# A change to a kernel

A Trainium2 kernel in raw Bass. Each change is traced through the code before it is run; then its result is given, and at the end why.

## The inputs

From the reference program:

~~~python
kernel_name = 'mk_seq_preln_d1_jaxref_r4_d8db09'
~~~

The reference program's inputs, by name, type and shape:

~~~text
L0_attn_x: float32 [8, 1024, 512]
L0_attn_W_to_kv: float32 [128, 512]
L0_attn_W_compress: float32 [64, 128]
L0_attn_ln_gamma: float32 [64]
L0_attn_ln_beta: float32 [64]
L0_attn_W_q_comp: float32 [64, 64]
L0_attn_W_kv_comp: float32 [128, 64]
L0_attn_W_comp2lat: float32 [128, 64]
L0_attn_W_out_res: float32 [512, 128]
L0_attn_b_out_res: float32 [512]
L0_ffn_W1: float32 [2048, 512]
L0_ffn_W2: float32 [512, 2048]
L0_ffn_W3: float32 [2048, 512]
~~~

## The kernel

This version passes the check below. Parts that the changes do not touch are left out, as marked.

~~~python
from collections import namedtuple
from contextlib import ExitStack
import numpy as np
import concourse.bass as bass
from concourse import mybir
F32 = mybir.dt.float32
F32R = mybir.dt.float32r
F16 = mybir.dt.float16
BF16 = mybir.dt.bfloat16
I32 = mybir.dt.int32
ALU = mybir.AluOpType
ACT = mybir.ActivationFunctionType
AX = mybir.AxisListType
NC = 16
NS = 8
NH = 16
NK = NS * NH
EPS = 1e-5
WTK, WCT, WQ, WK, WV, WCL, WOR, GB, BIAS, NSM = 0, 512, 576, 640, 704, 832, 896, 1408, 1410, 1922
HAD, IDN, IDD, MSK, ONE, NCST = 0, 128, 256, 320, 576, 577
SJ = (8, 9, 10, 11, 12, 13, 14, 15, 0, 1, 2, 3, 4, 5, 6, 7)
Tile = namedtuple("Tile", "S T O P E high low PT oh ol")
WFORM = (0, 4, 5, 1, 2, 6, 3)
XPLACE = ((0, 0), (0, 0), (0, 0), (0, 1), (1, 0), (1, 1), (0, 1))
ODD = 42
TILE0 = 19
NSLOT = 57
def slots(s, f):
    z = f - (4 if s == 0 else 3)
    return [(c, z - ODD * c) for c in range(2) if 0 <= z - ODD * c < NSLOT]
SCALE_AT = dict(zip((1, 5, 12, 20, 26, 32, 38, 44, 58, 62, 68, 76, 83, 92), range(2, NH)))
SPLIT_AT = {9 + i: i for i in range(16)}
SPLIT_END = {9 + 4 * i + 4: i for i in range(4)}
SUMS_AT = 6
def one(a):
    return a + 1
def tile_no(a, t):
    return 4 * a + t + 1
def group_no(a, t, g):
    return 12 * (a // 2) + 4 * (a % 2) + t * (1 + a % 2) + g + 1
def groups(a):
    return 1 + a % 2
def pt_no(a, t):
    return 32 * (tile_no(a, t) - 8)
def tile_slot(a, t):
    return TILE0 + (6 + 2 * (a % 2)) * t
def end_slot(a):
    return tile_slot(a, 3) + 7
def gu_no(k, i):
    return 7 * k + i + 1
def xf_no(s, i):
    return 7 * s + ((0, 2, 4, 1, 3, 5, 6)[i] if s == 0 else i) + 1
def xload_no(s, i):
    return 32 * ((3, 2, 2)[i % 3] * (s - 1) + i // 3 + 1)
def d_no(q, t):
    return 8 * q + t + 1
class Waits:
    def __init__(self, engine):
        self.engine, self.known = engine, {}
    def wait_ge(self, sem, value):
        if self.known.get(sem, 0) < value:
            self.engine.wait_ge(sem, value)
            self.known[sem] = value
class Steps:
    def __init__(self, waits, sem):
        self.waits, self.sem, self.n = waits, sem, 0
    def mark(self, instruction):
        instruction.then_inc(self.sem, 1)
        self.n += 1
        return self.n
    def after(self, n):
        self.waits.wait_ge(self.sem, n)
def build_kernel(nc, x, xT, w13, w13t, w2, small, cst, tab, wscr, w2scr, w2tmp, out):
    with ExitStack() as ctx:
        def sb(name, shape, dt):
            return ctx.enter_context(nc.sbuf_tensor(name, shape, dt))
        class S:
            pass
        def sem(name):
            return ctx.enter_context(nc.semaphore(name))
        H = sb("H", [128, 2, 4, 2, 1024], F16)
        W2S = sb("W2S", [128, 2, 4, 2, 512], F16)
        WS = sb("WS", [128, 2, 2, 7, 256], F16)
        XF = sb("XF", [128, 2, 7, 1024], F16)
        XS = sb("XS", [128, 2, 4, 512], F32)
        ring = sb("ring", [128, 16, 512], F32)
        WX = sb("WX", [128, 2048], F32)
        RAW = sb("RAW", [128, 4, 256], F32)
        sc = sb("sc", [128, 256], F32)
        SH = sb("SH", [128, 2, 512], F32)
        p5 = sb("p5", [128, 512], F32)
        tabs = sb("tabs", [128, 1024], F32)
        Q = sb("Q", [128, 512], F32R)
        Kh = sb("Kh", [128, 1024], F32R)
        Kl = sb("Kl", [128, 1024], F32R)
        V = sb("V", [128, 8, 128], F16)
        xraw = sb("xraw", [128, 2, 512], F32)
        xs = sb("xs", [128, 512], F32)
        PB = sb("PB", [128, 1024], F32)
        Ph = sb("Ph", [128, 1024], F16)
        Pl = sb("Pl", [128, 1024], F16)
        PT = sb("PT", [128, 2, 1024], F16)
# ... lines 103 to 118 left out
        XY = ctx.enter_context(nc.psum_tensor("XY", [128, 1024], F32))
        PF = ctx.enter_context(nc.psum_tensor("PF", [128, 4, 512], F32))
        PD = ctx.enter_context(nc.psum_tensor("PD", [128, 2, 512], F32))
        X, Y = XY[:, 0:512], XY[:, 512:1024]
        X16, Y16 = X.bitcast(F16), Y.bitcast(F16)
        WF = WX[:, 0:1792].rearrange("p (f c) -> p f c", f=7)
        dg = WX[:, 1792:2048]
        VT = Q
        G, U = PD[:, 0, :], PD[:, 1, :]
# ... lines 128 to 141 left out
        W2R = [b[:, o:o + 4096].bitcast(F32) for b in (other, w2s) for o in (0, 4096)]
        span = [slice(0, 128), slice(128, 384), slice(384, 768)]
        E0 = [PB[:, s] for s in span] + [hd]
        H0 = [Ph[:, s] for s in span] + [s16[:, 0:512]]
        L0 = [Pl[:, s] for s in span] + [s16[:, 512:1024]]
        PF01, PF23 = (PF[:, i:i + 2, :].rearrange("p a b -> p (a b)") for i in (0, 2))
        def own(a, t):
            o = ((oh, ol), (oh2, ol2))[t % 2]
            if a == 0:
                b = PF[:, t, :]
                return Tile(b, b, b[:, 0:128], b, E0[t], H0[t], L0[t], (PT[:, t % 2, :],), o[0], o[1])
            b = (XY[:, :], PF01, PF23, XY[:, :])[t]
            e, h, l, pt = ((PB2, Ph2, Pl2, PT2), (PB[:, :], Ph[:, :], Pl[:, :], PT))[t % 2]
            u, v = (512, 0) if t == 2 else (0, 512)
            return Tile(b, b[:, v:v + 512], b[:, u:u + 128], b[:, v:v + 512], e, h, l, (pt[:, 0, :], pt[:, 1, :]), o[0], o[1])
        def before(t):
            return (0, group_no(0, 3, 0), group_no(1, 0, 1), group_no(1, 1, 1))[t]
        def col1(a, t, i):
            c = (64, 192)[a] + 4 * t + i
            return st[:, c:c + 1]
        def work(a):
            b = PB2 if a == 1 else PB
            return b[:, 0:256], b[:, 256:512], b[:, 512:1024]
        def lat(a, i):
            return banks(a)[1].rearrange("p (t c) -> p t c", t=4)[:, :, 64 * i:64 * i + 64]
        def banks(a):
            return (PF[:, 0, :], PF[:, 1, :]) if a == 0 else (X, Y)
        had, idn, ones = cs[:, HAD:HAD + 128], cs[:, IDN:IDN + 128], cs[:, ONE:ONE + 1]
        idd, msk = cs[:, IDD:IDD + 64], cs[:, MSK:MSK + 128]
        gam, bet = wsm[:, GB:GB + 1], wsm[:, GB + 1:GB + 2]
        def colt(T, i):
            c = 64 + 8 * (T % 2) + i
            return st[:, c:c + 1]
        def xsrc(a, k):
            if a == 1:
                return XS[:, 1, k, :]
            return SH[:, k - 2, :] if a == 0 and k >= 2 else xraw[:, k % 2, :]
        def xparts(a, k):
            if a == 1 and k % 2:
                return Mh[:, :], Ml[:, :]
            b = slice(0, 512) if a % 2 == 0 and k % 2 == 0 else slice(512, 1024)
            return Kh[:, b], Kl[:, b]
        def home(a, t):
            return t + (4 + a // 2 % 2 * 8 if a % 2 else (0, 8, 16)[a // 2 % 3])
        def tenant(a):
            return a // 2 // (2 if a % 2 else 3)
        def xrow(a, t):
            r = home(a, t)
            return ring[:, r, :] if r < 16 else WX[:, t * 512:(t + 1) * 512]
        def xquarter(s, half, k):
            if s == 0:
                return XS[:, half, 2 * k:2 * k + 2, :].rearrange("p f (t c) -> p f t c", t=4)
            return XS[:, half, :, k * 256:(k + 1) * 256]
        def xblock(s, i):
            return xquarter(s, *XPLACE[i])
        def xpart(s, i, m):
            if s == 0:
                return XF[:, m, i, :].rearrange("p (t f c) -> p f t c", t=4, f=2)
            return staging(i, m).rearrange("p (t c) -> p t c", t=4)
        def staging(i, m):
            return ((Ph[:, :], Pl[:, :]), (PT[:, 0, :], PT[:, 1, :]),
                    tuple(PB[:, h * 512:(h + 1) * 512].bitcast(F16) for h in range(2)))[i % 3][m]
        def parts_taken(a, t):
            return (d_PT, pt_no(a, t) - 32) if pt_no(a, t) > 32 else (p_tr, group_no(1, 3, 1))
        def cuts(w):
            return [(s, min(w, s + 512)) for s in range(0, w, 512)]
        d_small, d_cst, d_tab, d_had = sem("d_small"), sem("d_cst"), sem("d_tab"), sem("d_had")
        d_tmp, d_w2v = sem("d_tmp"), [sem(f"d_w2v{i}") for i in range(2)]
        d_w2 = [sem(f"d_w2{q}") for q in range(4)]
        d_x = [sem(f"d_x{r}") for r in range(20)]
        d_xT = [sem(f"d_xT{k}") for k in range(8)]
        d_n = [sem(f"d_n{h}") for h in range(7)]
        d_raw, d_PT = sem("d_raw"), sem("d_PT")
        d_XF = [sem(f"d_XF{i}") for i in range(3)]
# ... lines 216 to 221 left out
        p_gu, p_d = sem("p_gu"), sem("p_d")
        a_xh, a_wc, a_id, a_cT, a_c0, a_wph = sem("a_xh"), sem("a_wc"), sem("a_id"), sem("a_cT"), sem("a_c0"), sem("a_wph")
        a_nm, a_VT, a_kh, a_k2, a_qh, a_m = sem("a_nm"), sem("a_VT"), sem("a_kh"), sem("a_k2"), sem("a_qh"), sem("a_m")
        a_ex, a_ph, a_PT, a_ol, a_xn = sem("a_ex"), sem("a_ph"), sem("a_PT"), sem("a_ol"), sem("a_xn")
        a_fe, a_sq, a_w2, a_sc, a_wh, a_xf = (sem(f"a_{s}") for s in ("fe", "sq", "w2", "sc", "wh", "xf"))
        a_cb, a_p5, a_sb, a_sc2, a_hi = (sem(f"a_{s}") for s in ("cb", "p5", "silB", "silC", "hi"))
        v_step = sem("v_step")
        v_cc, v_xl, v_wc, v_wf, v_pb, v_wg, v_wp = (sem(f"v_{s}") for s in ("cc", "xl", "wc", "wf", "pb", "wg", "wpl"))
        v_c0 = sem("v_c0")
        v_V, v_rk, v_yk, v_rq, v_xq, v_K, v_Q = (sem(f"v_{s}") for s in ("V", "rk", "yk", "rq", "xq", "K", "Q"))
        v_bn, v_ka, v_kg, v_bb, v_M = (sem(f"v_{s}") for s in ("bn", "ka", "kg", "bb", "M"))
        v_mx, v_pl, v_ri, v_oh, v_o, v_x2, v_xs = (sem(f"v_{s}") for s in ("mx", "pl", "ri", "oh", "o", "x2", "xs"))
        v_sc1, v_g2, v_s2, v_w2, v_wl = (sem(f"v_{s}") for s in ("sc1", "g2", "s2", "w2", "wl"))
        v_t, v_xf = sem("v_t"), sem("v_xf")
        v_c, v_e, v_hE, v_hA, v_lo, v_ev = (sem(f"v_{s}") for s in ("c", "e", "hE", "hA", "lo", "ev"))
        g_bias = sem("g_bias")
        g_dg, g_wm, g_s, g_wl = (sem(f"g_{s}") for s in ("dg", "wm", "s", "wl"))
        block = ctx.enter_context(nc.Block())
        @block.sync
        def _(sp):
            w = Waits(sp)
            def load_x(a):
                if tenant(a):
                    w.wait_ge(d_out[home(a, 0) // 4], 64 * tenant(a))
                elif a == 4:
                    w.wait_ge(a_wh, 2 * NH)
                    w.wait_ge(g_wl, NH)
                    w.wait_ge(v_wl, NH)
                    w.wait_ge(p_wb, NH)
                elif a >= 2:
                    w.wait_ge(v_bb, 1)
                    w.wait_ge(v_M, 1)
                    w.wait_ge(a_m, 4)
                for t in range(4):
                    sp.dma_start(xrow(a, t), x[(a * 4 + t) * 128:(a * 4 + t + 1) * 128, :]).then_inc(d_x[home(a, t)], 16)
            def load_xT(a, k):
                if a > 1:
                    w.wait_ge(v_xl, tile_no(a, k - 2) if k >= 2 else tile_no(a - 1, k + 2))
                sp.dma_start(xsrc(a, k), xT[a, :, k, :]).then_inc(d_xT[4 * a + k if a < 2 else k % 2], 16)
            def norm_rows(h):
                if h >= 7:
                    w.wait_ge(a_nm, 2 * (h - 7) + 2)
                sp.dma_start(rows[:, h % 7, :], w13[:, h, :]).then_inc(d_n[h % 7], 16)
            def load_w2(q):
                sp.dma_start(W2R[q], w2[:, q * 2048:(q + 1) * 2048]).then_inc(d_w2[q], 16)
            def store_half(q):
                w.wait_ge(a_fe, 4 * q + 4)
                sp.dma_start(w2tmp.rearrange("(p b) d -> p (b d)", b=16)[:, q * 2048:(q + 1) * 2048], W2R[q]).then_inc(d_tmp, 16)
            def load_had16():
                w.wait_ge(p_fm, NH)
                sp.dma_start(had, cst[:, NCST:NCST + 128]).then_inc(d_had, 16)
            def load_half(i):
                v = SJ[4 * i]
                w.wait_ge(d_tmp, 64)
                if i >= 2:
                    w.wait_ge(p_fm, NH + 4 * i - 4)
                rows128 = w2tmp.rearrange("(v p) d -> p v d", p=128)
                sp.dma_start(W2R[i % 2].rearrange("p (v d) -> p v d", v=4), rows128[:, v:v + 4, :]).then_inc(d_w2v[i % 2], 16)
            def load_raw(h):
                if h:
                    w.wait_ge(g_wm, 2 * h)
                sp.dma_start(RAW[:, :, :].rearrange("p f c -> p (f c)"), w13t[:, h, :]).then_inc(d_raw, 16)
            def store_forms(h):
                w.wait_ge(a_wh, 2 * h + 2)
                w.wait_ge(g_wl, h + 1)
                w.wait_ge(v_wl, h + 1)
                sp.dma_start(wscr[h], WS[:, h % 2].rearrange("p a b c -> p (a b c)")).then_inc(d_wst[h % 2], 16)
            def load_forms(k):
                h = k % NH
                if k < NH + 2:
                    w.wait_ge(d_wst[h % 2], 16 * 8)
                w.wait_ge(p_gu, gu_no(k - 2, 6))
                sp.dma_start(WS[:, h % 2].rearrange("p a b c -> p (a b c)"), wscr[h]).then_inc(d_wld[h % 2], 16)
            def store_w2(i):
                q = (2, 3, 0, 1)[i]
                w.wait_ge(v_w2, 4 * i + 4)
                sp.dma_start(w2scr[q], W2S[:, q % 2].rearrange("p a b c -> p (a b c)")).then_inc(d_w2st[q % 2], 16)
            def load_w2s(q):
                w.wait_ge(d_w2st[q % 2], 32)
                w.wait_ge(p_d, d_no(q - 2, 7))
                sp.dma_start(W2S[:, q % 2].rearrange("p a b c -> p (a b c)"), w2scr[q % 4]).then_inc(d_w2ld[q % 2], 16)
            def store(s, t):
                a = 2 * s + t // 4
                w.wait_ge(v_ev, d_no(4 * s + 3, t))
                sp.dma_start(out[(s * 8 + t) * 128:(s * 8 + t + 1) * 128, :], xrow(a, t % 4)).then_inc(d_out[home(a, 0) // 4], 16)
            def transposes(a, t):
                ns = 4 * (a % 2) + t + 1
                w.wait_ge(v_pl, group_no(a, t, groups(a) - 1))
                w.wait_ge(p_pv, group_no(a, t, 0) - 1)
                for h in range(2):
                    sp.dma_start_transpose(PT[:, h, 0:ns * 128].rearrange("p (s c) -> p s c", c=128),
                                           (Ph, Pl)[h][:, 0:ns * 128]).then_inc(d_PT, 16)
            def load_form(s, i):
                w.wait_ge(p_gu, gu_no(NH * s - 1, i))
                w.wait_ge(a_xf, xf_no(s, i))
                for m in range(2):
                    if m:
                        w.wait_ge(v_xf, xf_no(s, i))
                    sp.dma_start_transpose(XF[:, m, i, :].rearrange("p (b c) -> p b c", c=128), staging(i, m)).then_inc(d_XF[i % 3], 16)
            def attention(a, slot):
                for t in range(4):
                    if slot == tile_slot(a, t) + 3:
                        transposes(a, t)
                if slot in (0, 1):
                    load_xT(a, slot + 2)
                if slot == 3 and a > 1:
                    load_x(a)
                if slot == ODD - 5 and a + 1 < NC:
                    load_xT(a + 1, 0)
                    load_xT(a + 1, 1)
            sp.dma_start(wsm[:, 0:NSM], small).then_inc(d_small, 16)
            for k in range(4):
                load_xT(0, k)
            sp.dma_start(cs[:, :], cst[:, 0:NCST]).then_inc(d_cst, 16)
            load_x(0)
            for k in range(4):
                load_xT(1, k)
            sp.dma_start(tabs[:, :], tab).then_inc(d_tab, 16)
            load_x(1)
            for q in range(4):
                load_w2(q)
            for h in range(7):
                norm_rows(h)
            load_raw(0)
            store_half(0)
            norm_rows(7)
            norm_rows(8)
            norm_rows(9)
            norm_rows(10)
            store_half(1)
            norm_rows(11)
            norm_rows(12)
            load_raw(1)
            norm_rows(13)
            norm_rows(14)
            norm_rows(15)
            store_half(2)
            store_half(3)
            load_had16()
            load_half(0)
            load_half(1)
            store_forms(0)
            load_raw(2)
            store_forms(1)
            load_xT(2, 0)
            load_xT(2, 1)
            for k in range(NK):
                s, h = divmod(k, NH)
                for j in range(7):
                    if s + 1 < NS:
                        for c, slot in slots(s, 7 * h + j):
                            attention(2 * s + 2 + c, slot)
                    f = 7 * h + j
                    if s + 1 < NS:
                        if f == 105:
                            load_form(s + 1, 0)
                        if f == 106:
                            load_form(s + 1, 1)
                        if f == 108:
                            load_form(s + 1, 2)
                        if f == 110:
                            load_form(s + 1, 3)
                        if f == 111:
                            load_form(s + 1, 4)
                    if s:
                        if f == 0:
                            load_form(s, 5)
                        if f == 2:
                            load_form(s, 6)
                    if s and j == 0 and 1 <= h <= 4:
                        store(s - 1, 2 * h - 2)
                    if s and j == 3 and 1 <= h <= 4:
                        store(s - 1, 2 * h - 1)
                    if j == 2 and k % 4 == 0 and k >= 8:
                        load_w2s(k // 4)
                    if s == 0 and j == 3 and 1 <= h < NH - 1:
                        store_forms(h + 1)
                    if s == 0 and j == 6 and h < NH - 3:
                        load_raw(h + 3)
                    if s == 0 and 7 * h + j in SPLIT_END:
                        i = SPLIT_END[7 * h + j]
                        if i < 2:
                            load_half(i + 2)
                        store_w2(i)
                if NH <= k + 2 < NK:
                    load_forms(k + 2)
            for t in range(8):
                store(NS - 1, t)
            for s in range(NS - 3, NS):
                for a in (2 * s, 2 * s + 1):
                    w.wait_ge(d_out[home(a, 0) // 4], 64 * (tenant(a) + 1))
        @block.tensor
        def _(pe):
            w = Waits(pe)
            xfree = yfree = None
            def cproj(a, k):
                nonlocal xfree
                b, _ = banks(a)
                w.wait_ge(v_xl, tile_no(a, k))
                w.wait_ge(v_wc, 1)
                if k == 0 and a == 1:
                    w.wait_ge(v_pb, 1)
                elif k == 0 and a:
                    w.wait_ge(*xfree)
                h, l = xparts(a, k)
                pe.matmul(b, Wc[:, k, :], h, start=k == 0, stop=False)
                pe.matmul(b, Wc[:, k, :], l, start=False, stop=k == 3).then_inc(p_cp, 1)
                xfree = (a_cT, one(a))
            def latent(a):
                nonlocal yfree
# ... lines 432 to 462 left out
            def scores(a, t):
                nonlocal xfree, yfree
                ns = 4 * (a % 2) + t + 1
                W = max(256, ns * 128)
# ... lines 467 to 570 left out
            def hadamard(i, free=None):
                if free:
                    w.wait_ge(*free)
                elif i >= 2:
                    w.wait_ge(a_fe, i - 1)
                if i in (10, 11):
# ... lines 577 to 598 left out
            def sums():
                w.wait_ge(v_g2, 2)
                w.wait_ge(a_xn, 3)
                pe.matmul(G[:, 0:2], ones.broadcast_to([128, 128]), st[:, 2:4], start=True, stop=True).then_inc(p_g2, 1)
            def product(k, i):
                s, h = divmod(k, NH)
                bank = PF[:, (k % 2, 3, k % 2, 1 - k % 2, k % 2, 2, k % 2)[i], :]
                if h == 0 and s == 0:
                    w.wait_ge(v_xf, xf_no(s, i))
                elif h == 0:
                    w.wait_ge(d_XF[i % 3], xload_no(s, i))
                if i == 0:
# ... lines 611 to 739 left out
            pv1(1, 3, 0)
            pv1(1, 3, 1)
            outp1(1, 2)
            w.wait_ge(a_fe, NH)
            xtrans1(0, 0)
            outp1(1, 3)
            xtrans1(0, 1)
            xtrans1(0, 2)
            xtrans1(0, 3)
            w.wait_ge(v_x2, 8)
            xtrans1(1, 0)
            xtrans1(1, 1)
            xtrans1(1, 2)
            xtrans1(1, 3)
            for k in range(NK):
                s, h = divmod(k, NH)
                for i in range(7):
                    product(k, i)
                    if i in (1, 3, 5, 6):
                        down(4 * k + (1, 3, 5, 6).index(i) - 1)
                    f = 7 * h + i
                    if s + 1 < NS:
                        for c, slot in slots(s, f):
                            attention(2 * s + 2 + c, slot)
                    if s == 0 and f in SCALE_AT:
                        scale_rows(SCALE_AT[f])
                    if k == SUMS_AT // 7 and i == SUMS_AT % 7:
                        sums()
                    if s == 0 and f in SPLIT_AT:
                        hadamard2(SPLIT_AT[f])
            for i in (-1, 0, 2, 1, 3, *range(4, 16)):
                down(4 * NK + i)
        @block.scalar
        def _(ac):
            w = Waits(ac)
            def conv(a, k):
                if a < 2:
                    w.wait_ge(d_xT[4 * a + k], 16)
                else:
                    w.wait_ge(d_xT[k % 2], 16 * (2 * a + k // 2 - 2))
                if a == 0 and k >= 2:
                    w.wait_ge(p_cp, tile_no(0, k - 2))
                elif a == 1 and k % 2 == 0:
                    w.wait_ge(p_cp, tile_no(0, 3) if k == 0 else tile_no(1, k - 2))
                elif a == 1 and k == 3:
                    w.wait_ge(p_cp, tile_no(1, 1))
                elif a > 1:
                    w.wait_ge(p_cp, tile_no(a, k) - (1 if a % 2 else 2))
                    w.wait_ge(p_sc, tile_no(a - 1, 3))
                ac.activation(xparts(a, k)[0], xsrc(a, k), ACT.Copy).then_inc(a_xh, 1)
            def latent(a):
                w.wait_ge(p_cp, tile_no(a, 3))
                if a > 1:
                    w.wait_ge(v_pl, group_no(a - 1, 3, groups(a - 1) - 1))
                if a > 2 and a % 2 == 0:
                    w.wait_ge(p_gu, gu_no(NH * (a // 2 - 1), 6))
                ac.activation(work(a)[2], banks(a)[0], ACT.Copy).then_inc(a_cT, 1)
            def latent2(a):
                w.wait_ge(p_ct, one(a))
                if a > 1:
                    w.wait_ge(v_pl, group_no(a - 1, 3, groups(a - 1) - 1))
                ac.activation(work(a)[0].rearrange("p (t c) -> p t c", t=4), lat(a, 0), ACT.Copy).then_inc(a_c0, 1)
            def values(a):
                w.wait_ge(p_vt, one(a))
                if a:
                    w.wait_ge(p_pj, one(a) - 1)
                    w.wait_ge(p_sc, tile_no(a - 1, 3))
                ac.activation(VT[:, :], banks(a)[0].bitcast(F16)[:, 0:512], ACT.Copy, scale=1.0 / 256).then_inc(a_VT, 1)
            def rope_k(a):
                pos = a % 2 * 512
                h = Kh[0:64, pos:pos + 512]
                w.wait_ge(v_rk, one(a))
                if a:
                    w.wait_ge(p_sc, tile_no(a - 1, 3))
                p = PB2 if a == 1 else PB
                ac.activation(h, p[0:64, 0:512], ACT.Copy).then_inc(a_kh, 1)
                w.wait_ge(a_kh, one(a))
                ac.activation(Kh[64:128, pos:pos + 512], h.bitcast(F32), ACT.Copy).then_inc(a_k2, 1)
            def rope_q(a):
                p = PB2 if a == 1 else PB
                w.wait_ge(v_rq, one(a))
                ac.activation(Q[64:128, :], p[64:128, 0:512], ACT.Copy).then_inc(a_qh, 1)
# ... lines 822 to 832 left out
            def parts_o(a, t, h, l):
                w.wait_ge(v_oh, tile_no(a, t))
                ac.activation(l[0:64, :], h[0:64, :].bitcast(F32), ACT.Copy).then_inc(a_ol, 1)
# ... lines 836 to 853 left out
            def norms(h, i):
                w.wait_ge(d_n[h % 7], 16 * (h // 7 + 1))
                c = 96 + i * 16 + h
                r = rows[:, h % 7, i * 512:(i + 1) * 512]
                ac.activation(r, r, ACT.Square, accum_out=st[:, c:c + 1]).then_inc(a_nm, 1)
# ... lines 859 to 866 left out
            def high1(a, t):
                f, n, width = own(a, t), tile_no(a, t), (4 * a + t + 1) * 128
                w.wait_ge(a_ex, n)
                if a:
                    w.wait_ge(p_tr, before(t))
                for s, e in cuts(width):
                    ac.activation(f.high[:, s:e], f.E[:, s:e], ACT.Copy, scale=4096.0).then_inc(a_ph, 1)
            def trans1(a, t, g):
                f = own(a, t)
                k = 2 * (min(4 * a + t + 1, 4 * g + 4) - 4 * g) * 128
                w.wait_ge(p_tr, group_no(a, t, g))
                w.wait_ge(p_pv, before(t) if a else max(0, t - 1))
                ac.activation(f.PT[g][:, 0:k], f.T.bitcast(F16)[:, 0:k], ACT.Copy).then_inc(a_PT, 1)
            def parts_o1(a, t):
                f = own(a, t)
                w.wait_ge(v_oh, tile_no(a, t))
                ac.activation(f.ol[0:64, :], f.oh[0:64, :].bitcast(F32), ACT.Copy).then_inc(a_ol, 1)
            def xtrans1(a, t):
                w.wait_ge(p_xt, tile_no(a, t))
                w.wait_ge(v_xl, 8)
                ac.activation(XS[:, a, :, t * 128:(t + 1) * 128], ((G, U), (X, Y))[a][t % 2].rearrange("p (j c) -> p j c", j=4),
                              ACT.Copy).then_inc(a_xn, 1)
            def square2(q):
                w.wait_ge(d_w2[q], 16)
                if q:
                    w.wait_ge(a_sq, q)
                ac.activation(junk[:, 0:2048], W2R[q], ACT.Square, accum_out=afs[:, 66 + q:67 + q]).then_inc(a_sq, 1)
            def hadamard(i):
                w.wait_ge(p_fm, i + 1)
                w.wait_ge(a_sq, i // 4 + 1)
                ac.activation(W2R[i // 4][:, i % 4 * 512:(i % 4 + 1) * 512], (G, U)[i % 2], ACT.Copy).then_inc(a_fe, 1)
# ... lines 898 to 904 left out
            def scale_rows(h):
                w.wait_ge(p_wb, h + 1)
                w.wait_ge(g_wm, 2 * h)
                ac.activation(sc[:, :], (G, U, Y)[min(h, 2)][:, 0:256], ACT.Copy).then_inc(a_sc, 1)
            def forms_high(h, part):
# ... lines 910 to 917 left out
            def tokens_high(s, i):
                rows = v_xs if s else a_xn
                if i in (0, 3):
                    w.wait_ge(rows, tile_no(2 * s, 3))
                elif i == 5:
                    w.wait_ge(rows, tile_no(2 * s + 1, 3))
                else:
                    w.wait_ge(v_t, 4 * s + {1: 1, 4: 2, 2: 3, 6: 4}[i])
                if s == 0:
                    w.wait_ge(a_nm, 2 * NH)
                elif i >= 3:
                    w.wait_ge(d_XF[i % 3], xload_no(s, i - 3))
                elif i == 0:
                    w.wait_ge(d_PT, pt_no(2 * s + 1, 3))
                elif i == 1:
                    w.wait_ge(p_pv, group_no(2 * s + 1, 3, 1))
                else:
                    w.wait_ge(v_pl, group_no(2 * s + 1, 3, 1))
                ac.activation(xpart(s, i, 0), xblock(s, i), ACT.Copy).then_inc(a_xf, 1)
            def copy_b(k):
                w.wait_ge(p_gu, gu_no(k, 0))
                w.wait_ge(v_hA, k)
                ac.activation(PF[:, 1 - k % 2, :], PF[:, k % 2, :], ACT.Copy).then_inc(a_cb, 1)
            def copy_p5(k):
                w.wait_ge(p_gu, gu_no(k, 1))
                w.wait_ge(v_e, k)
                ac.activation(p5[:, :], PF[:, 3, :], ACT.Copy).then_inc(a_p5, 1)
            def silu(k, i):
                w.wait_ge(p_gu, gu_no(k, (3, 5)[i]))
                w.wait_ge(a_hi, k)
                w.wait_ge(v_lo, k)
                ac.activation(SH[:, i, :], PF[:, (1 - k % 2, 2)[i], :], ACT.Silu, scale=afs[:, k % NH:k % NH + 1]).then_inc((a_sb, a_sc2)[i], 1)
            def high(k):
                q = k // 4
                w.wait_ge(v_hA, k + 1)
                w.wait_ge(v_hE, k + 1)
                if q >= 2:
                    w.wait_ge(p_d, d_no(q - 2, 7))
                ac.activation(H[:, q % 2, k % 4, 0, :], SH[:, :, :].rearrange("p i c -> p (i c)"), ACT.Copy).then_inc(a_hi, 1)
# ... lines 957 to 1084 left out
            tokens_high(0, 0)
            forms_high(1, 0)
            forms_high(1, 1)
            xtrans1(1, 0)
            xtrans1(1, 1)
            tokens_high(0, 3)
            xtrans1(1, 2)
            xtrans1(1, 3)
            def fill(k, j):
                s, h = divmod(k, NH)
                f = 7 * h + j
                if s + 1 < NS:
                    for c, slot in slots(s, f):
                        attention(2 * s + 2 + c, slot)
                if s == 0 and f in SCALE_AT:
                    scale_rows(SCALE_AT[f])
                if s == 0 and f in SPLIT_AT:
                    split2(SPLIT_AT[f])
                if s + 1 < NS:
                    if f == 96:
                        tokens_high(s + 1, 0)
                    if f == 103:
                        tokens_high(s + 1, 1)
                    if f == 105:
                        tokens_high(s + 1, 2)
                    if f == 108:
                        tokens_high(s + 1, 3)
                    if f == 109:
                        tokens_high(s + 1, 4)
                    if f == 111:
                        tokens_high(s + 1, 5)
                if s and f == 1:
                    tokens_high(s, 6)
            for k in range(NK):
                s, h = divmod(k, NH)
                split = s == 0 and 1 <= h < NH - 1
                if k:
                    high(k - 1)
                    if k % 4 == 0:
                        fill(k - 1, 6)
                copy_b(k)
                if k == 0:
                    for i in (1, 4, 2, 5):
                        tokens_high(0, i)
                if split:
                    forms_high(h + 1, 0)
                fill(k, 0)
                copy_p5(k)
                if split:
                    forms_high(h + 1, 1)
                fill(k, 1)
                fill(k, 2)
                silu(k, 0)
                if k == 0:
                    tokens_high(0, 6)
                fill(k, 3)
                fill(k, 4)
                silu(k, 1)
                fill(k, 5)
                if k % 4 < 3:
                    fill(k, 6)
            high(NK - 1)
        @block.vector
        def _(ve):
            w = Waits(ve)
            sv = Steps(w, v_step)
            def newton(v, y, t, steps, k):
                for _ in range(steps):
                    sv.after(k)
                    k = sv.mark(ve.tensor_tensor(t, y, y, ALU.mult))
                    sv.after(k)
                    k = sv.mark(ve.tensor_tensor(t, t, v, ALU.mult))
                    sv.after(k)
                    k = sv.mark(ve.scalar_tensor_tensor(y, t, 1.5, y, ALU.add, ALU.mult))
                return k
            def guess(v, y, ti, k):
                sv.after(k)
                k = sv.mark(ve.tensor_scalar(ti, v.bitcast(I32), 1, None, ALU.logical_shift_right))
                sv.after(k)
                sv.mark(ve.tensor_scalar(v, v, -0.5, None, ALU.mult))
                return sv.mark(ve.tensor_scalar(y.bitcast(I32), ti, -1.0, 1597463007.0, ALU.mult, ALU.add))
            def power(dst, src, mul, add, s, k):
                sv.after(k)
                k = sv.mark(ve.tensor_scalar(s, src, mul, add, ALU.mult, ALU.add))
                sv.after(k)
                return ve.tensor_scalar(dst.bitcast(I32), s, 23, None, ALU.logical_shift_left)
            def conv(a, k):
                h, l = xparts(a, k)
                w.wait_ge(a_xh, tile_no(a, k))
                if a == 0 and k >= 2:
                    w.wait_ge(p_cp, tile_no(0, k - 2))
                elif a > 1:
                    w.wait_ge(p_cp, tile_no(a, k) - (1 if a % 2 else 2))
                ve.tensor_tensor(l, xsrc(a, k), h.bitcast(F32), ALU.subtract).then_inc(v_xl, 1)
            def xstats(a, ts):
                for t in ts:
# ... lines 1181 to 1186 left out
            def latent_sum(a):
                c3 = work(a)[0].rearrange("p (t c) -> p t c", t=4)
                w.wait_ge(a_c0, one(a))
                ve.tensor_tensor(c3, lat(a, 1), c3, ALU.add).then_inc(v_c0, 1)
            def squares(a):
                c0b, c1b, _ = work(a)
                w.wait_ge(v_c0, one(a))
                k = sv.mark(ve.tensor_tensor(c1b, c0b, c0b, ALU.mult))
                sv.after(k)
                return sv.mark(ve.tensor_reduce(st[:, 40:44], c1b.rearrange("p (t c) -> p t c", t=4), AX.X, ALU.add))
# ... lines 1197 to 1204 left out
            def norm1_root(a):
                k = newton(st[:, 48:52], st[:, 52:56], st[:, 56:60], 3, kept["norm1"])
                sv.after(k)
                kept["norm1"] = sv.mark(ve.tensor_scalar(st[:, 52:56], st[:, 52:56], 256.0, None, ALU.mult))
# ... lines 1209 to 1221 left out
            def half_of(i):
                return slice(0, 64) if i else slice(64, 128)
# ... lines 1224 to 1236 left out
            def rope_sum(a, i):
                b = PB2 if a == 1 else PB
                p = b[half_of(i), 0:512]
                w.wait_ge((v_xq, v_yk)[i], 2 * one(a))
                ve.tensor_tensor(p, p, b[half_of(i), 512:1024], ALU.add).then_inc((v_rq, v_rk)[i], 1)
# ... lines 1242 to 1265 left out
            def low(a, t):
                T, width = tile_no(a, t), (4 * (a % 2) + t + 1) * 128
                for g, (s, e) in enumerate(cuts(width)):
                    w.wait_ge(a_ph, group_no(a, t, g))
                    w.wait_ge(*parts_taken(a, t))
                    ve.scalar_tensor_tensor(Pl[:, s:e], PB[:, s:e], 4096.0, Ph[:, s:e], ALU.mult, ALU.subtract).then_inc(v_pl, 1)
                w.wait_ge(a_ex, T)
                if T > 2:
                    w.wait_ge(v_x2, T - 2)
                k = sv.mark(ve.tensor_scalar(colt(T - 1, 2), colt(T - 1, 1), float(2 ** 20), None, ALU.mult))
                sv.after(k)
                ve.reciprocal(colt(T - 1, 2), colt(T - 1, 2)).then_inc(v_ri, 1)
            def parts_o(a, t, b, h, l):
                w.wait_ge(p_pv, group_no(a, t, groups(a) - 1))
                ve.tensor_copy(h[:, :], b).then_inc(v_oh, 1)
                w.wait_ge(v_oh, tile_no(a, t))
                ve.tensor_tensor(l[64:128, :], b[0:64, :], h[0:64, :].bitcast(F32), ALU.subtract).then_inc(v_o, 1)
# ... lines 1283 to 1290 left out
            def norm2(a):
                sv.after(kept["x2"])
                if a:
                    w.wait_ge(v_xs, 4 * a)
                for t in range(4):
                    k = sv.mark(ve.bn_aggr(st[:, 184 + 2 * t:186 + 2 * t], st[:, 160 + 6 * t:166 + 6 * t]))
                sv.after(k)
                var = st[:, 184:192].rearrange("p (t c) -> p t c", t=4)[:, :, 1]
                k = sv.mark(ve.tensor_scalar(st[:, 80:84], var, EPS, None, ALU.add))
                kept["norm2"] = guess(st[:, 80:84], st[:, 84:88], sti[:, 4:8], k)
            def norm2_root(a):
                k = newton(st[:, 80:84], st[:, 84:88], st[:, 88:92], 3, kept["norm2"])
                sv.after(k)
                kept["norm2"] = sv.mark(ve.tensor_scalar(st[:, 84:88], st[:, 84:88], 512.0, None, ALU.mult))
            def xnorm(a, t):
                sv.after(kept["norm2"])
                w.wait_ge(v_xf, 7 * (a // 2))
                ve.tensor_scalar(XS[:, a % 2, t, :], xrow(a, t), st[:, 184 + 2 * t:185 + 2 * t], st[:, 84 + t:85 + t],
                                 ALU.subtract, ALU.mult).then_inc(v_xs, 1)
            kept = {}
            def attention(a, slot):
                if slot < 4:
                    conv(a, slot)
                if slot == 6:
                    latent_sum(a)
                if slot == 7:
                    kept["squares"] = squares(a)
                    xstats(a, (0, 1))
                if slot == 8:
                    kept["stats"] = xstats(a, (2, 3))
                if slot == 9:
                    norm1(a)
                if slot == 10:
                    norm1_root(a)
                if slot == 11:
                    norm1_parts(a)
                if slot == 14:
                    rope(a, 1)
                if slot == 15:
                    rope_sum(a, 1)
                    rope(a, 0)
                if slot == 16:
                    rope_low(a, 1)
                    rope_sum(a, 0)
                if slot == 17:
                    rope_low(a, 0)
                for t in range(4):
                    at = slot - tile_slot(a, t)
                    if at == 7:
                        outp(a, t)
                    if at == 0:
                        maxima(a, t)
                    if at == 2:
                        low(a, t)
                    if at == 4 + groups(a):
                        parts_o(a, t, X[:, 0:128], oh, ol)
                    if slot == end_slot(a) + 3 + t:
                        xnorm(a, t)
                if slot == end_slot(a) + 1:
                    norm2(a)
                if slot == end_slot(a) + 2:
                    norm2_root(a)
            def max1(a, t):
                f, W = own(a, t), (4 * a + t + 1) * 128
                d = f.S[:, W - 128:W]
                w.wait_ge(p_sc, tile_no(a, t))
                k = sv.mark(ve.tensor_tensor(d, d, msk, ALU.add))
                sv.after(k)
                k = sv.mark(ve.tensor_reduce(col1(a, t, 1), f.S[:, 0:W], AX.X, ALU.max))
                sv.after(k)
                ve.tensor_scalar(col1(a, t, 0), col1(a, t, 1), -0.125, None, ALU.mult).then_inc(v_mx, 1)
            def low1(a, t):
                f = own(a, t)
                for g, (s, e) in enumerate(cuts((4 * a + t + 1) * 128)):
                    w.wait_ge(a_ph, group_no(a, t, g))
                    if a:
                        w.wait_ge(p_tr, before(t))
                    ve.scalar_tensor_tensor(f.low[:, s:e], f.E[:, s:e], 4096.0, f.high[:, s:e], ALU.mult, ALU.subtract).then_inc(v_pl, 1)
                k = sv.mark(ve.tensor_scalar(col1(a, t, 2), col1(a, t, 1), float(2 ** 20), None, ALU.mult))
                sv.after(k)
                ve.reciprocal(col1(a, t, 2), col1(a, t, 2)).then_inc(v_ri, 1)
            def parts_o1(a, t):
                f, n = own(a, t), tile_no(a, t)
                w.wait_ge(p_pv, group_no(a, t, groups(a) - 1))
                if n > 2:
                    w.wait_ge(p_op, n - 2)
                ve.tensor_copy(f.oh[:, :], f.O).then_inc(v_oh, 1)
                w.wait_ge(v_oh, n)
                ve.tensor_tensor(f.ol[64:128, :], f.O[0:64, :], f.oh[0:64, :].bitcast(F32), ALU.subtract).then_inc(v_o, 1)
            def outp1(a, t):
                f, n, xt = own(a, t), tile_no(a, t), xrow(a, t)
                w.wait_ge(p_op, n)
                w.wait_ge(v_ri, n)
                w.wait_ge(g_bias, n)
                ve.scalar_tensor_tensor(xt, f.P, col1(a, t, 2), xt, ALU.mult, ALU.add).then_inc(v_x2, 1)
                w.wait_ge(v_x2, n)
                kept["x2"] = sv.mark(ve.bn_stats(st[:, 160 + 6 * t:166 + 6 * t], xt))
# ... lines 1388 to 1458 left out
            def forms_low(h):
                w.wait_ge(a_wh, 2 * h + 2)
                ve.tensor_tensor(WS[:, h % 2, 1, 4:7, :], WF[:, 4:7, :], WS[:, h % 2, 0, 4:7, :], ALU.subtract).then_inc(v_wl, 1)
            def tokens_low(s, i):
                w.wait_ge(a_xf, xf_no(s, i))
                ve.tensor_tensor(xpart(s, i, 1), xblock(s, i), xpart(s, i, 0), ALU.subtract).then_inc(v_xf, 1)
# ... lines 1465 to 1471 left out
            def sum_c(k):
                w.wait_ge(p_gu, gu_no(k, 2))
                w.wait_ge(a_p5, k + 1)
                w.wait_ge(a_sc2, k)
                ve.tensor_tensor(PF[:, 2, :], PF[:, k % 2, :], p5[:, :], ALU.add).then_inc(v_c, 1)
            def sum_e(k):
                w.wait_ge(p_gu, gu_no(k, 4))
                ve.tensor_tensor(PF[:, 3, :], PF[:, k % 2, :], p5[:, :], ALU.add).then_inc(v_e, 1)
            def hidden(k, i):
                if i:
                    w.wait_ge(a_sc2, k + 1)
                    w.wait_ge(v_e, k + 1)
                else:
                    w.wait_ge(a_sb, k + 1)
                    w.wait_ge(p_gu, gu_no(k, 6))
                h = k % NH
                ve.scalar_tensor_tensor(SH[:, i, :], PF[:, (k % 2, 3)[i], :], afs[:, 16 + h:17 + h], SH[:, i, :], ALU.mult,
                                        ALU.mult).then_inc((v_hA, v_hE)[i], 1)
            def low_part(k):
                q = k // 4
                w.wait_ge(a_hi, k + 1)
                w.wait_ge(v_hA, k + 1)
                w.wait_ge(v_hE, k + 1)
                ve.tensor_tensor(H[:, q % 2, k % 4, 1, :], SH[:, :, :].rearrange("p i c -> p (i c)"), H[:, q % 2, k % 4, 0, :],
                                 ALU.subtract).then_inc(v_lo, 1)
# ... lines 1497 to 1627 left out
            tokens_low(0, 5)
            def fill(k, j):
                s, h = divmod(k, NH)
                if s + 1 < NS:
                    for c, slot in slots(s, 7 * h + j):
                        attention(2 * s + 2 + c, slot)
                f = 7 * h + j
                if s == 0:
                    if f == SUMS_AT - 2:
                        scales(4, NH, 2)
                        sums()
                    if f == SUMS_AT + 2:
                        scale2()
                    if f in SPLIT_AT:
                        split2(SPLIT_AT[f])
                if s + 1 < NS:
                    if f == 97:
                        tokens_low(s + 1, 0)
                    if f == 102:
                        tokens_sum(s + 1, 1)
                    if f == 103:
                        tokens_sum(s + 1, 4)
                    if f == 104:
                        tokens_low(s + 1, 1)
                        tokens_sum(s + 1, 2)
                    if f == 106:
                        tokens_low(s + 1, 2)
                    if f == 109:
                        tokens_low(s + 1, 3)
                    if f == 110:
                        tokens_low(s + 1, 4)
                        tokens_sum(s + 1, 6)
                if s:
                    if f == 0:
                        tokens_low(s, 5)
                    if f == 2:
                        tokens_low(s, 6)
            for k in range(NK):
                s, h = divmod(k, NH)
                if k:
                    hidden(k - 1, 0)
                    if k % 4 == 0:
                        fill(k - 1, 6)
                    low_part(k - 1)
                fill(k, 0)
                fill(k, 1)
                if s == 0 and 1 <= h < NH - 1:
                    forms_low(h + 1)
                if k:
                    out_rows((k - 1) // 4 - 1, 2 * ((k - 1) % 4) + 1)
                sum_c(k)
                if k == 0:
                    tokens_sum(0, 6)
                fill(k, 2)
                fill(k, 3)
                sum_e(k)
                if k == 0:
                    tokens_low(s, 6)
                fill(k, 4)
                hidden(k, 1)
                out_rows(k // 4 - 1, 2 * (k % 4))
                fill(k, 5)
                if k % 4 < 3:
                    fill(k, 6)
            hidden(NK - 1, 0)
            out_rows(NK // 4 - 2, 7)
            low_part(NK - 1)
            for t in range(8):
                out_rows(NK // 4 - 1, t)
        @block.gpsimd
        def _(gp):
            w = Waits(gp)
            def bias(a, ts):
                for t in ts:
                    w.wait_ge(v_bn, tile_no(a, t))
                    w.wait_ge(v_bb, 1)
                    gp.tensor_tensor(xrow(a, t), xrow(a, t), bb[:, :], ALU.add).then_inc(g_bias, 1)
            def diagonals(h):
                w.wait_ge(v_sc1, 1 if h < 4 else 2)
                w.wait_ge(d_cst, 16)
                w.wait_ge(p_wb, h)
                for i in range(2):
                    c = 128 + i * 16 + h
                    gp.tensor_scalar(dg[:, i * 128:(i + 1) * 128], idn, st[:, c:c + 1], None, ALU.mult).then_inc(g_dg, 1)
            def forms(h):
                w.wait_ge(a_sc, h + 1)
                w.wait_ge(d_raw, 16 * (h + 1))
                w.wait_ge(a_wh, 2 * h)
                w.wait_ge(v_wl, h)
                w.wait_ge(g_wl, h)
                for i in range(2):
                    u, v = (b[:, 2 * i:2 * i + 2, :].rearrange("p f (k c) -> p (f k) c", k=2) for b in (RAW, WF))
                    f = sc[:, i * 128:(i + 1) * 128].unsqueeze(1).broadcast_to([128, 4, 128])
                    gp.tensor_tensor(v, u, f, ALU.mult).then_inc(g_wm, 1)
                w.wait_ge(g_wm, 2 * h + 2)
                gp.tensor_tensor(WF[:, 4, :], WF[:, 2, :], WF[:, 3, :], ALU.add).then_inc(g_s, 1)
                w.wait_ge(g_s, 4 * h + 1)
                gp.tensor_tensor(WF[:, 2, :], WF[:, 0, :], WF[:, 2, :], ALU.subtract).then_inc(g_s, 1)
                gp.tensor_tensor(WF[:, 5, :], WF[:, 4, :], WF[:, 0, :], ALU.subtract).then_inc(g_s, 1)
                w.wait_ge(g_s, 4 * h + 3)
                gp.tensor_tensor(WF[:, 6, :], WF[:, 1, :], WF[:, 5, :], ALU.subtract).then_inc(g_s, 1)
            def forms_low(h):
                w.wait_ge(a_wh, 2 * h + 1)
                gp.tensor_tensor(WS[:, h % 2, 1, 0:4, :], WF[:, 0:4, :], WS[:, h % 2, 0, 0:4, :], ALU.subtract).then_inc(g_wl, 1)
            def attention(a, slot):
                if slot in (8, 9):
                    bias(a, (2 * slot - 16, 2 * slot - 15))
            bias(0, range(4))
            bias(1, range(4))
            diagonals(0)
            diagonals(1)
            forms(0)
            forms_low(0)
            forms(1)
            diagonals(2)
            forms_low(1)
            for k in range(NK):
                s, h = divmod(k, NH)
                for j in range(7):
                    f = 7 * h + j
                    if s + 1 < NS:
                        for c, slot in slots(s, f):
                            attention(2 * s + 2 + c, slot)
                    if s == 0:
                        if j == 0 and 1 <= h < NH - 1:
                            forms_low(h + 1)
                        if j == 1 and h < NH - 3:
                            diagonals(h + 3)
                        if j == 2 and h < NH - 2:
                            forms(h + 2)
# ... lines 1758 to 1769 left out
def kernel(L0_attn_x, L0_attn_W_to_kv, L0_attn_W_compress, L0_attn_ln_gamma, L0_attn_ln_beta, L0_attn_W_q_comp,
# ... lines 1771 to 1774 left out
    x = a(L0_attn_x).reshape(NC * 512, 512)
    xT = x.reshape(NC, 512, 4, 128).transpose(0, 3, 2, 1)
    w13 = np.stack([a(w).reshape(NH, 128, 512).transpose(1, 0, 2) for w in (L0_ffn_W1, L0_ffn_W3)], 2)
    w13 = w13.reshape(128, NH, 1024)
# ... lines 1779 to 1789 left out
    cst, tab = constants()
    arrays = {"x": x, "xT": xT, "w13": w13, "w13t": w13t, "w2": w2, "small": small, "cst": cst, "tab": tab}
    arrays = {k: np.ascontiguousarray(v) for k, v in arrays.items()}
    nc = bacc.Bacc("TRN2", target_bir_lowering=False, num_devices=1)
    aps = {k: nc.dram_tensor(k, v.shape, mybir.dt.from_np(v.dtype), kind="ExternalInput").ap() for k, v in arrays.items()}
    out = nc.dram_tensor("out", (NC * 512, 512), F32, kind="ExternalOutput").ap()
    wscr = nc.dram_tensor("wscr", (NH, 128, 3584), F16, kind="Internal").ap()
    w2tmp = nc.dram_tensor("w2tmp", (2048, 512), F32, kind="Internal").ap()
    w2scr = nc.dram_tensor("w2scr", (4, 128, 4096), F16, kind="Internal").ap()
# ... lines 1799 to 1802 left out
~~~

## The check

Each version is built for the chip and then run in the instruction-level simulator with its race detector on. The run must end, and the outputs must be finite and agree with the reference within bounds. A version can fail by a data race, a semaphore race, a deadlock, NaN or inf, wrong values, a read of memory that it has not written, or a refusal by the build. The simulator fills memory that was never written with NaN and refuses most reads of bytes that still belong to an earlier tile.

## Change 1, to the kernel above

~~~diff
--- before.py
+++ after.py
@@ -24,7 +24,7 @@
 XPLACE = ((0, 0), (0, 0), (0, 0), (0, 1), (1, 0), (1, 1), (0, 1))
 ODD = 42
 TILE0 = 19
-NSLOT = 57
+NSLOT = 73
 def slots(s, f):
     z = f - (4 if s == 0 else 3)
     return [(c, z - ODD * c) for c in range(2) if 0 <= z - ODD * c < NSLOT]
@@ -54,6 +54,9 @@
     return 32 * ((3, 2, 2)[i % 3] * (s - 1) + i // 3 + 1)
 def d_no(q, t):
     return 8 * q + t + 1
+def norm2_slots(a):
+    e = end_slot(a)
+    return (e + 1, e + 2, e + 3, e + 4, e + 5, e + 6) if a % 2 else (62, 64, 65, 66, 70, 72)
 class Waits:
     def __init__(self, engine):
         self.engine, self.known = engine, {}
@@ -175,7 +178,13 @@
         def xsrc(a, k):
             if a == 1:
                 return XS[:, 1, k, :]
+            if a >= 4 and k >= 2:
+                return RAW[:, :, :].rearrange("p f c -> p (f c)")[:, (k - 2) * 512:(k - 1) * 512]
             return SH[:, k - 2, :] if a == 0 and k >= 2 else xraw[:, k % 2, :]
+        def xT_loaded(a, k):
+            if a < 2:
+                return d_xT[4 * a + k], 16
+            return (d_xT[k % 2], 16 * (2 * a + k // 2 - 2)) if a < 4 else (d_xT[4 + k], 16 * (a - 2))
         def xparts(a, k):
             if a == 1 and k % 2:
                 return Mh[:, :], Ml[:, :]
@@ -255,9 +264,13 @@
                 for t in range(4):
                     sp.dma_start(xrow(a, t), x[(a * 4 + t) * 128:(a * 4 + t + 1) * 128, :]).then_inc(d_x[home(a, t)], 16)
             def load_xT(a, k):
-                if a > 1:
+                if a >= 4:
+                    w.wait_ge(v_xl, tile_no(a - 1, 3))
+                    if k >= 2:
+                        w.wait_ge(g_wm, 2 * NH)
+                elif a > 1:
                     w.wait_ge(v_xl, tile_no(a, k - 2) if k >= 2 else tile_no(a - 1, k + 2))
-                sp.dma_start(xsrc(a, k), xT[a, :, k, :]).then_inc(d_xT[4 * a + k if a < 2 else k % 2], 16)
+                sp.dma_start(xsrc(a, k), xT[a, :, k, :]).then_inc(xT_loaded(a, k)[0], 16)
             def norm_rows(h):
                 if h >= 7:
                     w.wait_ge(a_nm, 2 * (h - 7) + 2)
@@ -322,13 +335,13 @@
                 for t in range(4):
                     if slot == tile_slot(a, t) + 3:
                         transposes(a, t)
-                if slot in (0, 1):
+                if slot in (0, 1) and a <= 4:
                     load_xT(a, slot + 2)
                 if slot == 3 and a > 1:
                     load_x(a)
                 if slot == ODD - 5 and a + 1 < NC:
-                    load_xT(a + 1, 0)
-                    load_xT(a + 1, 1)
+                    for k in range(2 if a <= 3 else 4):
+                        load_xT(a + 1, k)
             sp.dma_start(wsm[:, 0:NSM], small).then_inc(d_small, 16)
             for k in range(4):
                 load_xT(0, k)
@@ -392,7 +405,7 @@
                         store(s - 1, 2 * h - 2)
                     if s and j == 3 and 1 <= h <= 4:
                         store(s - 1, 2 * h - 1)
-                    if j == 2 and k % 4 == 0 and k >= 8:
+                    if j == 2 and k % 4 == 1 and k >= 8:
                         load_w2s(k // 4)
                     if s == 0 and j == 3 and 1 <= h < NH - 1:
                         store_forms(h + 1)
@@ -773,10 +786,7 @@
         def _(ac):
             w = Waits(ac)
             def conv(a, k):
-                if a < 2:
-                    w.wait_ge(d_xT[4 * a + k], 16)
-                else:
-                    w.wait_ge(d_xT[k % 2], 16 * (2 * a + k // 2 - 2))
+                w.wait_ge(*xT_loaded(a, k))
                 if a == 0 and k >= 2:
                     w.wait_ge(p_cp, tile_no(0, k - 2))
                 elif a == 1 and k % 2 == 0:
@@ -1118,11 +1128,11 @@
             for k in range(NK):
                 s, h = divmod(k, NH)
                 split = s == 0 and 1 <= h < NH - 1
+                if k and k % 4 == 0:
+                    fill(k - 1, 6)
+                copy_b(k)
                 if k:
                     high(k - 1)
-                    if k % 4 == 0:
-                        fill(k - 1, 6)
-                copy_b(k)
                 if k == 0:
                     for i in (1, 4, 2, 5):
                         tokens_high(0, i)
@@ -1344,11 +1354,11 @@
                         low(a, t)
                     if at == 4 + groups(a):
                         parts_o(a, t, X[:, 0:128], oh, ol)
-                    if slot == end_slot(a) + 3 + t:
+                    if slot == norm2_slots(a)[2 + t]:
                         xnorm(a, t)
-                if slot == end_slot(a) + 1:
+                if slot == norm2_slots(a)[0]:
                     norm2(a)
-                if slot == end_slot(a) + 2:
+                if slot == norm2_slots(a)[1]:
                     norm2_root(a)
             def max1(a, t):
                 f, W = own(a, t), (4 * a + t + 1) * 128
@@ -1668,8 +1678,9 @@
                     hidden(k - 1, 0)
                     if k % 4 == 0:
                         fill(k - 1, 6)
+                fill(k, 0)
+                if k:
                     low_part(k - 1)
-                fill(k, 0)
                 fill(k, 1)
                 if s == 0 and 1 <= h < NH - 1:
                     forms_low(h + 1)
~~~

### Trace

1. Hunks in order.
- `NSLOT` goes from 57 to 73.
- `norm2_slots` is new.
- `xsrc` sends `a >= 4, k >= 2` to `RAW`, and `xT_loaded` picks `d_xT` indices and values.
- `load_xT` gets new waits on `v_xl` and `g_wm`.
- SP `attention` keeps the slot 0 and 1 loads only for `a <= 4`, and issues four loads at slot 37 once a > 3.
- `load_w2s` moves from k%4==0 to k%4==1 (`W2S`, `d_w2ld`).
- ScalarE `conv` waits through `xT_loaded`.
- ScalarE runs `copy_b(k)` before `high(k - 1)`.
- VectorE `norm2`, `norm2_root` and `xnorm` move for even a.
- VectorE runs `fill(k, 0)` before `low_part(k - 1)`.

2. Slot range. For c=0, z reaches 107 (s=0) or 108, so slots 0..72 all occur. For c=1, slots reach 65 or 66. Odd a has `end_slot` = 19+24+7 = 50, giving slots 51..56, the same as before. Even a has 44, formerly 45..50, now 62, 64, 65, 66, 70, 72. The last is f=76 (s=0) or f=75. Every one is reached. The printed SP, VectorE and GpSimd slot tests are equalities or `slot < 4`, so slots 57..72 fire nothing else in them. PE and ScalarE `attention` are left out.

3. Are the statistics of even a overwritten before the late `norm2`? It reads `st[:,160:184]`. The printed writer form is `bn_stats(st[:, 160 + 6*t ...])`, one per tile. The odd chunk's `outp(a,0)` is at slot 19+7=26, z=68, after `norm2` at z=62. `xnorm` at z=65, 66, 70, 72 reads `st[184:192]` and `st[84:88]`; the next writer is odd `norm2` at z=51+42=93. `colt` reaches columns 64..79 and `norm1_root` uses 48..59, neither meeting 80..91. `sti[:,4:8]` is written and read inside `norm2`'s own guess. `xstats(odd)` at z=49, 50 now precedes even `norm2`; its destination columns are left out. Nothing printed puts it in 160..191.

4. Does `kept["x2"]` still cover the right tiles? At z=62 the latest `outp` is even t=3 at z=44, since odd `outp` begins at z=68. Its step number orders `bn_aggr`. The wait `v_xs >= 4*a` for a=2 is 8, and at odd a=3 it is 12, after the four even `xnorm` at z≤72. The counts hold.

5. Do consumers of `XS` half 0 start too early? `tokens_high(s+1, 0)` is at f=96 and waits `v_xs >= tile_no(2*(s+1), 3)`, which is 12 for s=0; `xnorm(2,3)` is at f=76. `tokens_low(s+1,0)` is at f=97. On the other side, `xnorm` waits `v_xf >= 7*(a//2)`, so the previous tokens are consumed. Both directions are closed by these waits. `xrow` for an even chunk returns to its home only three pairs later, so the delayed read keeps its data.

6. Who writes `RAW` before `conv(4,2)` reads it? `load_xT(4,0)` and `load_xT(4,1)` issue at `attention(3,37)`, f=4+42+37=83 of s=0; with a=3 the range is 2, so RAW is untouched. k=2 and 3 issue at `attention(4,0)` and `(4,1)`, f=3 and 4 of s=1. They wait `v_xl >= 16` and `g_wm >= 32`. `forms(15)` runs at k=13, j=2, after `d_raw >= 256`, so 32 means that all sixteen raw loads landed and were read. SP issued `load_raw(15)` at k=12, j=6, before this wait, so no cycle forms.

7. Later chunks. At `attention(4,37)`, four loads for a=5 wait `v_xl >= tile_no(4,3)` = 20. That needs `conv(4,3)` at slot 3, long before slot 37. `conv` on VectorE follows `a_xh`, so the ScalarE reads of the same bytes are also behind that count. For a=15 the loads come from a=14, slot 37; `a + 1 < NC` stops there. `xraw` holds k=0,1 and `RAW[0:512]`, `RAW[512:1024]` hold k=2,3: four separate places.

8. DMA counts. `d_xT[4+k]` has 16 from a=1. For a=4 the target is 16*2=32, for a=5 it is 48, for a=15 it is 208: one load each. For a=2,3 the old formula on `d_xT[0/1]` gives 32, 48, 64, 80, and a≥4 never adds there. Can two loads share a semaphore in flight? The Trainium skill's DMA page warns of that case. Each new load waits for `v_xl` of the whole previous chunk, which descends from ScalarE's full-count wait, so no mixture can meet a wait.

9. `load_w2s` runs at k=9,13,...,125 for q=2..31, thirty loads as before. For q=2 it waits `p_d >= d_no(0,7)` = 8, and `d_w2st` 32. By the loop `down(4*k + index - 1)` with sixteen per q, q=0 ends at index 31, k=8, and q=2 begins at index 48, k=12. The load sits at k=9, three steps ahead. SP waits between k=8 and k=9 concern q≤1 output and p_gu of k=8. The `down` body is left out.

10. ScalarE order. Does `copy_b(k)` lose protection? It waits `p_gu` of (k,0) and `v_hA >= k`; the latter finishes `hidden(k-1,0)`, the reader of `PF[:,1-k%2]`. `high(k-1)` keeps waits on `v_hA`, `v_hE`, and `p_d`. `silu(k,0)` still comes after it with `a_hi >= k` and `v_lo >= k`, so SH is not overwritten. Could PE need `a_hi=k` before p_gu(k,0)? The first `down` of a new q at k%4==0 is index 4k, after product(k,3). `product` waits are left out in part; nothing printed ties (k,0) to `a_hi`.

11. VectorE order. `fill(k,0)` now precedes `low_part(k-1)`. ScalarE's first visible need of `v_lo=k` is `silu(k,0)`, after fills 0, 1 and 2; PE's attention at (k,0) lies before `down(4k-1)`. So whatever `fill(k,0)` awaits from ScalarE's `fill(k,0)` does not lie behind `v_lo=k`. `low_part` still waits `a_hi >= k`, from `high(k-1)`, which sits before ScalarE's `fill(k,0)`. Final trip: `high(NK-1)` and `low_part(NK-1)` are unchanged.

12. Weighing. The riskiest new access is the x load into `RAW`, closed by `w.wait_ge(g_wm, 2 * NH)` and `w.wait_ge(v_xl, tile_no(a - 1, 3))`. Residual risk lies in left-out `product` waits and `xstats` columns. No fault is found in the printed lines, so a pass is forecast.

Verdict before the run: it passes the check (chance of passing: 85 in 100).

### Result

The version passed the check. It also gave the right result on a Trainium2 chip.

## Why change 1 passed

A near version deadlocked:

~~~text
DeadlockException: Deadlock detected!
simulate(): machine quiescent with 45 timeline(s) still parked — deadlock:
  core 0 I-13589: parked on SemWait { wait: SyncWait { sync_type: semaphore, id: 233, ant_name: Some("v_oh"), wait_mode: sem_ge_imm, wait_value: Some(15), wait_reg: None }, receive_overhead_ns: 8 }
  core 0 I-17300: parked on SemWait { wait: SyncWait { sync_type: semaphore, id: 173, ant_name: Some("p_pv"), wait_mode: sem_ge_imm, wait_value: Some(22), wait_reg: None }, receive_overhead_ns: 7 }
[cut]
~~~

From that version to this one:

~~~diff
--- before.py
+++ after.py
@@ -267,5 +267,6 @@
                 if a >= 4:
                     w.wait_ge(v_xl, tile_no(a - 1, 3))
-                    w.wait_ge(g_wm, 2 * NH)
+                    if k >= 2:
+                        w.wait_ge(g_wm, 2 * NH)
                 elif a > 1:
                     w.wait_ge(v_xl, tile_no(a, k - 2) if k >= 2 else tile_no(a - 1, k + 2))
~~~

The change could most easily have broken at the loads for chunk 4. `load_xT(4, 0)` and `load_xT(4, 1)` are issued from `attention(3, 37)`, at f = 4 + 42 + 37 = 83, so k = 11, j = 6. Full `g_wm` is 32 and needs `forms(15)`, which waits `d_raw` 256. SP issues `load_raw(14)` only after that attention call, and `load_raw(15)` at k = 12, j = 6.

`if k >= 2:` keeps SP from waiting there. k = 0, 1 go to `xraw` and need no protection of `RAW`. k = 2, 3 come at f = 3 and 4 of s = 1, after every raw load was issued.

In the near version the wait is unconditional. SP parks at slot 37 while `g_wm` can reach at most 28. `transposes(3, 2)` belongs to slot 35 + 3 = 38 and is never issued. The message fits: `p_pv` 22 is `group_no(3, 2, 1)` and `v_oh` 15 is `tile_no(3, 2)`, both likely the `parts_o(3, 2)` waits behind that missing transpose. The shown part does not name SP's wait, and the PE lines are left out. The rule comes from the code: a queue cannot wait for a count that needs its own later instruction.

The trace in hindsight. The forecast was right. Step 6 decided it: it placed the chunk 4 loads at f=83 and at f=3, 4 of s=1, and put `load_raw(15)` before the `g_wm` wait. It did not say that the same wait at f=83 would deadlock.

Step 9 is false in "SP waits between k=8 and k=9 concern q≤1 output and p_gu of k=8". At k=8 no `store` or `load_forms` is issued; `load_forms` begins at k=14. The printed waits there include `a_wh` 20 in `store_forms(9)` and `g_wm` 22 in `load_raw(11)`.

Steps 3, 9 and 10 rested partly on left-out lines (`xstats`, `down`, `product`). The pass settles those doubts for the simulator, and the chip gave the right result.

To carry over. When a prefetch gains a wait that protects a reused buffer, check at each issue point that the awaited count needs nothing the same queue issues later, and that the wait applies only to loads that use that buffer.
